# A change to a kernel

A Trainium2 kernel in raw Bass for eight cores. Each change is traced through the code before it is run; then its result is given, and at the end why.

## The inputs

The reference program's inputs, by name, type and shape, before any split over the cores:

~~~text
L0_attn_x: float32 [4, 512, 512]
L0_attn_Wqk_w: float32 [128, 512]
L0_attn_Wqk_b: float32 [128]
L0_attn_Wv_w: float32 [64, 512]
L0_attn_Wv_b: float32 [64]
L0_attn_Wo_w: float32 [512, 64]
L0_attn_Wo_b: float32 [512]
L0_ffn_base_W: float32 [512, 512]
L0_ffn_base_b: float32 [512]
L0_ffn_router_W: float32 [15, 512]
L0_ffn_router_b: float32 [15]
L0_ffn_A: float32 [8, 16, 512]
L0_ffn_B: float32 [8, 512, 16]
L0_ffn_expert_map: int32 [15]
L0_c: float32 [4, 512]
L0_wmod: float32 [512, 3072]
L1_attn_wq: float32 [512, 512]
L1_attn_wk: float32 [512, 128]
L1_attn_wv: float32 [512, 128]
L1_attn_wo: float32 [512, 512]
L1_ffn_W: float32 [512, 512]
L1_ffn_b: float32 [512]
L1_ffn_Wq: float32 [256, 512]
L1_ffn_Wk: float32 [256, 512]
L1_ffn_A: float32 [8, 16, 512]
L1_ffn_Bm: float32 [8, 512, 16]
L1_c: float32 [4, 512]
L1_wmod: float32 [512, 3072]
~~~

## The kernel

This version passes the check below. Parts that the changes do not touch are left out, as marked.

~~~python
import concourse.bass as bass
from concourse import mybir
from contextlib import ExitStack
F32 = mybir.dt.float32
F32R = mybir.dt.float32r
BF16 = mybir.dt.bfloat16
I32 = mybir.dt.int32
ALU = mybir.AluOpType
ACT = mybir.ActivationFunctionType
AX = mybir.AxisListType
CORES = 8
P = 128
D = 512
N = 512
TT = N // P
CH = D // P
OWN = P // 2
NQ = TT * OWN
UT = NQ // P
# ... lines 20 to 23 left out
NMAP = 15
E, R, DK = 8, 16, 32
# ... lines 26 to 32 stand in the diff
STEPS = 4
BLK = 32
STACK = 3 * BLK
JW = 4
HALF = P // 2
# ... lines 38 to 47 stand in the diff
UNIT1 = [(k, kt, pr, n_pr) for kt, pr, n_pr in KM1 for k in range(2)]
NU = len(UNIT1)
# ... lines 50 to 64 stand in the diff
        at[u] = free.pop(0)
        used.append((u, h // HEADS, kt))
        if h % HEADS == HEADS - 1:
            done = [n for n, g, k in used if g == h // HEADS and k == kt]
            used = [e for e in used if e[0] not in done]
            free += [at[n] for n in done]
    return at
SLOT0 = slots0()
def waits0():
    holder, waits = {}, {}
    for u, (h, kt) in enumerate(ORDER0):
        if SLOT0[u] in holder:
            g, k = ORDER0[holder[SLOT0[u]]]
            waits[u] = TT * (g // HEADS) + k
# ... lines 79 to 89 stand in the diff
NORM1 = {16: 0, 28: 1, 40: 2}
RAW1 = {14: 0, 26: 1, 38: 2}
BACK1 = 32
# ... lines 93 to 99 stand in the diff
        n, r = jobs.get(bank, 0), reads_done.get(bank, 0)
        table[job] = (bank, n, r, r + reads)
        jobs[bank], reads_done[bank] = n + 1, r + reads
    add("mod0.0", "A"), add("mod0.1", "T")
    for c, bank in enumerate(("X0", "X1", "X2", "K0")):
        add(f"t0.{c}", bank)
    add("qk0", "K1", 2), add("v0", "K2", 2)
    add("sq0.0", "T"), add("sk0.0", "K1"), add("sk0.1", "K0"), add("sq0.1", "K2")
# ... lines 108 to 117 stand in the diff
    for j, bank in enumerate(("X0", "K1")):
        add(f"ob0.{j}", bank)
    add("mod1.0", "T"), add("mod1.1", "T")
    for q, bank in enumerate(("X1", "X2", "K2", "A")):
        add(f"y0.{q}", bank)
    for c, bank in enumerate(("X0", "K0", "K1", "X1")):
        add(f"t1.{c}", bank)
    add("ar0.0", "X2", 2), add("ar0.1", "K2", 2)
    for q, bank in enumerate(("A", "K1", "K0", "X0")):
        add(f"y1.{q}", bank)
    add("w1", "X1")
    for c, bank in enumerate(("X2", "K2", "X1", "A")):
# ... lines 130 to 146 left out
        bank = ("A", "X2")[quad % 2]
# ... lines 148 to 151 left out
    for u, bank in enumerate(("X0", "X1")):
        add(f"nt1.3.{u}", bank, 2)
    for u, bank in enumerate(("A", "K2")):
        add(f"ob1.1.{u}", bank)
    add("y2.0", "K0"), add("y2.1", "K1")
    add("t3.0", "K2", 2), add("t3.1", "A", 2)
    add("ar1", "X2"), add("s0", "T", 2), add("s1", "X0", 2)
# ... lines 159 to 165 stand in the diff
GATES = (2, 5)
MOD_JOBS = [f"gate{layer}.{GATES.index(kind)}" if kind in GATES else f"mod{layer}.{kind}"
            for layer in range(2) for kind in MOD_ORDER[layer]]
BANKS = ["X0", "X1", "X2", "K0", "K1", "K2", "T", "A"]
def build(nc, t):
    with ExitStack() as ctx:
# ... lines 172 to 176 left out
        xq = sb("xq", [P, UT, D])
        hT = sb("hT", [P, CH, N])
        hTR = sb("hTR", [P, CH, N], F32R)
        hTL = sb("hTL", [P, CH, N], F32R)
        QS = sb("QS", [P, STEPS, REP // 2, TT, 2 * OWN], F32R)
        KS = sb("KS", [P, STEPS, N], F32R)
        PR = sb("PR", [P, 2, PRW])
        strips = sb("strips", [P, TT, KV, STRIP])
# ... lines 185 to 187 left out
        wmod = sb("wmod", [P, RING, CH, D])
        wsum = sb("wsum", [P, 2, D])
        wqk0 = sb("wqk0", [P, CH, P])
        wv0 = sb("wv0", [P, CH, H0 * HD0])
        wo0 = sb("wo0", [H0 * HD0 + 1, D])
# ... lines 193 to 196 left out
        wv1 = sb("wv1", [P, CH, P])
        wq1 = sb("wq1", [P, CH, D])
        wo1 = sb("wo1", [P, CH, D])
# ... lines 200 to 202 left out
        bv = sb("bv", [P, H0 * HD0])
# ... lines 204 to 212 left out
        ident = sb("ident", [P, P])
        identr = sb("identr", [P, P], F32R)
# ... lines 215 to 217 left out
        zeros = sb("zeros", [P, CH])
# ... lines 219 to 227 left out
        silu = sb("silu", [P, 2 * CH])
        modc = sb("modc", [P, 2, 6, CH])
        gsign = sb("gsign", [P, D], BF16)
        gate = sb("gate", [P, 2, D])
# ... lines 232 to 237 left out
        mcol = sb("mcol", [P, 2, 2, 8])
        mpad = sb("mpad", [P, 2, TT, P], F32R)
# ... lines 240 to 251 left out
        QS0 = QS[:, :, :, :, :].rearrange("p g r t n -> p (g r t n)")[:, 0:2 * N].rearrange("p (s n) -> p s n", s=2)
        KS0 = KS[:, 0:2, :]
        part_hi, part_lo = hTR[:, 3, :], hTL[:, 3, :]
# ... lines 255 to 260 left out
        raw0, raw1 = [w[:, :, :].rearrange("p c n -> p (c n)") for w in (wqk0, wv1)]
        oT0 = oT1[0:H0 * HD0 + 1, 0:2, :].rearrange("p a n -> p (a n)")
        hw = oT1[:, 0:2, :].rearrange("p a (t n) -> p (a t) n", t=2)
        hwT = oT1[:, 2:4, :].rearrange("p a (t n) -> p (a t) n", t=2)
        ps = {k: ctx.enter_context(nc.psum_tensor(k, [P, 512], F32)) for k in BANKS}
# ... lines 266 to 272 stand in the diff
        s_init = sem("init")
        s_const = sem("const")
        s_part, s_rows, s_silub = sem("ones_part"), sem("ones_rows"), sem("silu_spread")
        s_silu_e, s_silu = sem("silu_e"), sem("silu")
        s_fours, s_gstep, s_gate = sem("fours_set"), sem("gate_step"), sem("gate_bounded")
        s_wog, s_wg, s_bg = sem("wo_gated"), sem("w_gated"), sem("bias_gated")
# ... lines 279 to 284 left out
        s_mhi, s_mlo = sem("max_high"), sem("max_low")
        s_pv = sem("values_done")
        s_hhi, s_hlo = sem("h_high"), sem("h_low")
# ... lines 288 to 294 stand in the diff
            else:
                eng.wait_ge(s_pv, 2 * TT - 1 + p // TT * (TT - 1) + p % TT + 1 if layer else p + 1)
        def bank(job):
            return ps[JOBS[job][0]]
        def free(eng, job):
            b, _, r, _ = JOBS[job]
            if r:
                eng.wait_ge(read[b], r)
        def filled(eng, job):
            b, n, _, _ = JOBS[job]
            eng.wait_ge(full[b], n + 1)
        def drained(eng, job, short=0):
            b, _, _, r = JOBS[job]
            eng.wait_ge(read[b], r - short)
        def fill(job):
            return full[JOBS[job][0]]
        def drain(job):
            return read[JOBS[job][0]]
# ... lines 313 to 316 left out
        XN_AT = [sum(XN_TILES[:p]) for p in range(5)]
        HT_AT = {1: 0, 3: CH}
        def column_parts(u):
# ... lines 320 to 325 stand in the diff
            def chunks(w):
                return w.rearrange("(c p) n -> p c n", p=P)
            def row_to_all(dst, v, s):
                sp.dma_start(dst, v.rearrange("(a n) -> a n", a=1).to_broadcast([P, v.shape[0]])).then_inc(s, 16)
            def load_mod(layer, i):
                n = 6 * layer + i
                kind = MOD_ORDER[layer][i]
                if n < CHUNKED:
                    for c in range(CH):
# ... lines 335 to 341 stand in the diff
                sp.dma_start(wmod[:, n % RING, :, :], chunks(t[f"wmod{layer}"])[:, :, kind * D:(kind + 1) * D])\
                    .then_inc(ld_mod[n % RING], 16)
            sp.dma_start(c_in[:, :], t["c"]).then_inc(ld["c"], 16)
            sp.dma_start(consts[:, :], t["consts"]).then_inc(ld["consts"], 16)
            for q in range(TT):
                sp.dma_start(x[:, q, :], t["x"][q * P:(q + 1) * P, :]).then_inc(ld[f"x{q}"], 16)
# ... lines 348 to 358 stand in the diff
            sp.dma_start(wB[:, :], t["wB0"]).then_inc(ld["ffn0"], 16)
            row_to_all(bias[:, :], t["bbase"], ld["ffn0"])
            row_to_all(brout[:, :], t["brout"], ld["ffn0"])
            row_to_all(emap[:, :], t["emap"], ld["maps"])
            sp.dma_start(maskq[:, :], t["maskq"]).then_inc(ld["masks"], 16)
            load_mod(0, 5)
# ... lines 365 to 378 stand in the diff
            row_to_all(bias[:, :], t["b1"], ld["bias1"])
            filled(sp, "y1.3")
            sp.dma_start(wB[:, :], t["wB1"]).then_inc(ld["b1"], 16)
            for q in range(TT):
                drained(sp, f"y1.{q}")
            for odd in range(2):
                sp.dma_start(xq[odd * OWN:(odd + 1) * OWN, :, :], x[0:OWN, odd::2, :]).then_inc(ld["xq"], 16)
            load_mod(1, 5)
            filled(sp, "q1.1")
            sp.dma_start(wQK[:, :, :], chunks(t["wQK1"])).then_inc(ld["wqk1"], 16)
            filled(sp, "k1")
            sp.dma_start(wA1[:, :, :], chunks(t["wA1"])).then_inc(ld["a1"], 16)
            for u in range(UT):
                parts = column_parts(u)
                for i, part in enumerate(parts):
                    drained(sp, f"y3.{u}", len(parts) - 1 - i)
                    sp.dma_start(t["out"][u * P:(u + 1) * P, part], xq[:, u, part]).then_inc(ld["out"], 16)
            sp.wait_ge(ld["out"], 16 * (UT + 1))
        @block.gpsimd
        def _(gp):
# ... lines 399 to 417 left out
            def deviation(p, q):
                n = LN_AT[p] + q
                gp.wait_ge(s_stats, n + 1)
                gp.tensor_tensor(vareps[:, q:q + 1], mv[:, q, 1:2], epscol[:, :], ALU.add).then_inc(s_var, 1)
                gp.wait_ge(s_var, n + 1)
                gp.tensor_tensor(rstd[:, q:q + 1], vareps[:, q:q + 1], half[:, :], ALU.pow).then_inc(s_rstd, 1)
                if q == XN_TILES[p]:
                    return
                gp.wait_ge(s_rstd, n + 1)
                gp.tensor_scalar(shifts[:, q:q + 1], mv[:, q, 0:1], rstd[:, q:q + 1], -1.0, ALU.mult, ALU.mult).then_inc(s_shift, 1)
            def gated(w, which, s):
                gp.tensor_tensor(w, w, gate[0:w.shape[0], which, :], ALU.mult).then_inc(s, 1)
            def gated_bias():
                gp.tensor_tensor(gbias[:, :], bias[:, :], gate[:, 1, :], ALU.mult).then_inc(s_bg, 1)
# ... lines 432 to 441 left out
            for a in (1, 2, PICK_HI + 2):
                gp.tensor_copy(pick1[:, :, a:a + 5:4, :], ident[:, :].rearrange("p (i k d) -> p i k d", k=2, d=HD1)).then_inc(s_folded, 1)
            for a in range(2):
                gp.tensor_tensor(folded[:, a, :], ident[:, 0:OWN], ident[:, OWN:P], ALU.add).then_inc(s_folded, 1)
            gp.wait_ge(ld["maps"], 16)
            gp.tensor_copy(emapf[:, :], emap[:, :]).then_inc(s_emap, 1)
# ... lines 448 to 467 stand in the diff
            def low_parts(p, lo, hi, src):
                for c in range(CH):
                    gp.wait_ge(s_hhi, HT_AT[p] + c + 1)
                    gp.tensor_tensor(lo[:, c, :], src[:, c, :], hi[:, c, :].bitcast(F32), ALU.subtract).then_inc(s_hlo, 1)
            low_parts(1, hTL, hTR, hT)
# ... lines 473 to 479 left out
            gp.wait_ge(ld["wqk1"], 16)
# ... lines 481 to 483 left out
            gp.wait_ge(s_gate, 3)
            gp.wait_ge(ld["wo1"], 16 * 4)
# ... lines 486 to 518 left out
        def _(act):
            def modulation(layer, kind):
                job = f"mod{layer}.{kind}"
                filled(act, job)
                act.activation(modc[:, layer, kind, :], bank(job)[:, 0:CH], ACT.Identity, bias=ones[:, 0:1] if kind % 3 else 0.0)\
                    .then_inc(drain(job), 1)
            def modulated(p, c):
                shift, scale = modulated_scale(p // 2, p)
                scale_made(act, p)
                filled(act, f"t{p}.{c}")
                act.activation(hT[:, c, :], bank(f"t{p}.{c}")[:, :], ACT.Identity,
                               scale=scale[:, c:c + 1], bias=shift[:, c:c + 1]).then_inc(drain(f"t{p}.{c}"), 1)
# ... lines 531 to 543 left out
            def copy(dst, job, src):
                act.activation(dst, src, ACT.Copy).then_inc(drain(job), 1)
            def key_stack(layer, job, dst):
                filled(act, job)
                act.activation(dst, bank(job)[:, :], ACT.Identity, bias=ones_rows[:, layer:layer + 1]).then_inc(drain(job), 1)
            act.wait_ge(ld["c"], 16)
            act.activation(c_e[:, :], c_in[:, :], ACT.Exp, scale=-1.0).then_inc(s_silu_e, 1)
            normalised(0, x)
            modulation(0, 0)
            modulation(0, 1)
            for c in (0, 2):
                modulated(0, c)
            filled(act, "qk0")
            act.activation(part_hi, bank("qk0")[:, :], ACT.Identity, bias=bqk).then_inc(drain("qk0"), 1)
# ... lines 558 to 579 stand in the diff
                copy(raw0[:, half], "pv0", bank("pv0")[:, half])
            modulation(0, 3)
            for j in range(2):
                half = slice(j * N // 2, (j + 1) * N // 2)
# ... lines 584 to 590 left out
            act.activation(lg[:, :, 0:NMAP], lg[:, :, 0:NMAP], ACT.Exp).then_inc(s_ex, 1)
# ... lines 592 to 638 left out
            for u in range(UNITS1):
                k, kt, pr, n_pr = UNIT1[u % NU]
# ... lines 641 to 673 left out
        def _(dve):
# ... lines 675 to 687 left out
            def norm(p, tokens, jobs):
                for q in range(LN_TILES[p]):
                    src = tokens[:, q, :]
                    if q in BY_PE.get(p, ()):
                        filled(dve, jobs[q])
                        src = bank(jobs[q])[:, :]
                    elif jobs:
                        if p == 2:
                            dve.wait_ge(s_xb, q + 1)
                        residual(tokens[:, q, :], jobs[q])
                        drained(dve, jobs[q])
                    else:
                        dve.wait_ge(ld[f"x{q}"], 16)
                    statistics(p, q, src)
                if q < XN_TILES[p]:
                    return
                dve.wait_ge(s_rstd, LN_AT[p] + q + 1)
                dve.tensor_scalar(xn[:, q, :], tokens[:, q, :], mv[:, q, 0:1], rstd[:, q:q + 1], ALU.subtract, ALU.mult)\
                    .then_inc(s_xn_last, 1)
            def modulated(p, c, src, dst, job):
                shift, scale = modulated_scale(p // 2, p)
                scale_made(dve, p)
                filled(dve, job)
                dve.tensor_scalar(dst, src, scale[:, c:c + 1], shift[:, c:c + 1], ALU.mult, ALU.add).then_inc(drain(job), 1)
            def maxima_split(n, high, low, m, before):
                if before:
                    filled(dve, before)
                dve.tensor_tensor(high, m, m, ALU.max).then_inc(s_mhi, 1)
                dve.wait_ge(s_mhi, n + 1)
                dve.tensor_tensor(low, m, high.bitcast(F32), ALU.subtract).then_inc(s_mlo, 1)
            def mod_part(layer, kind, c):
                n = 6 * layer + MOD_ORDER[layer].index(kind)
                if n < CHUNKED:
                    dve.wait_ge(ld_first[n][c], 16)
                elif c == 0:
# ... lines 723 to 729 stand in the diff
                    dve.tensor_scalar(wsum[:, turn % 2, :], w, f, None, ALU.mult).then_inc(s_mstep, 1)
                else:
                    dve.wait_ge(s_mstep, (turn - 1) * (CH - 1) + c)
                    dve.scalar_tensor_tensor(out=wsum[:, turn % 2, :], in0=w, scalar=f, in1=wsum[:, turn % 2, :], op0=ALU.mult,
                                             op1=ALU.add).then_inc(s_mstep if c < CH - 1 else s_msum, 1)
# ... lines 735 to 742 stand in the diff
                    dve.wait_ge((s_wog, s_bg)[which], 1)
                if n:
                    dve.wait_ge(s_gate, n)
                dve.tensor_scalar(gsign[:, :], bank(job)[:, :], 0.0, 0.5, ALU.is_ge, ALU.subtract).then_inc(s_gstep, 1)
                dve.wait_ge(s_gstep, n + 1)
                dve.tensor_tensor(g, bank(job)[:, :], gsign[:, :], ALU.mult).then_inc(drain(job), 1)
                drained(dve, job)
                dve.scalar_tensor_tensor(out=g, in0=g, scalar=2 * GATE_MIN, in1=gsign[:, :], op0=ALU.max, op1=ALU.mult)\
                    .then_inc(s_gate, 1)
            dve.wait_ge(s_silu_e, 1)
            dve.tensor_scalar(c_e[:, :], c_e[:, :], 1.0, None, ALU.add).then_inc(s_silu, 1)
            dve.wait_ge(s_silu, 1)
            dve.reciprocal(c_e[:, :], c_e[:, :]).then_inc(s_silu, 1)
            dve.wait_ge(s_silu, 2)
            dve.tensor_tensor(silu[:, :], c_in[:, :], c_e[:, :], ALU.mult).then_inc(s_silu, 1)
            dve.memset(fours[:, :], 4.0).then_inc(s_fours, 1)
            dve.memset(oT0[H0 * HD0:H0 * HD0 + 1, :], 1.0).then_inc(s_const, 1)
            def spread(layer):
# ... lines 761 to 772 stand in the diff
                rows = ident[:, :].rearrange("p (j n) -> p j n", j=heads)[:, :, at:at + 2]
# ... lines 774 to 780 stand in the diff
            filled(dve, "qk0")
            drained(dve, "qk0", 1)
            dve.scalar_tensor_tensor(out=part_lo, in0=bank("qk0")[:, :], scalar=bqk, in1=part_hi.bitcast(F32),
# ... lines 784 to 795 stand in the diff
                filled(dve, job)
                dve.tensor_reduce(mcol[:, h // 2 % 2, h % 2, qt:qt + 1], bank(job)[:, :], AX.X, ALU.max, negate=True)\
                    .then_inc(drain(job), 1)
                if n == TT:
                    filled(dve, "v0")
                    dve.wait_ge(ld["bv"], 16)
                    dve.wait_ge(s_init, 9)
                    for part in range(2):
                        heads = slice(HEADS * part, HEADS * (part + 1))
                        dve.tensor_tensor(strips[:, :, heads, part * HD0:(part + 1) * HD0],
# ... lines 806 to 821 stand in the diff
            dve.tensor_tensor(onehot[:, :, :], emapf[:, None, :].to_broadcast([P, E, NMAP]),
                              eids[:, :, None].to_broadcast([P, E, NMAP]), ALU.is_equal).then_inc(s_onehot, 1)
            dve.wait_ge(s_onehot, 1)
            dve.tensor_tensor(onehot[:, :, :], onehot[:, :, :], onehot[:, :, :], ALU.add).then_inc(s_onehot, 1)
            def sums_inverted(job, rec, sums_at, reads):
                filled(dve, job)
                dve.reciprocal(rec, sums_at).then_inc(drain(job), 1)
                drained(dve, job, reads)
            for j in range(2):
# ... lines 831 to 834 left out
                for i in range(2):
                    b = slice(HEADS * i, HEADS * (i + 1))
                    dve.tensor_tensor(on[:, 2 * j, i * HALF:(i + 1) * HALF].rearrange("p (s j d) -> p s j d", s=2, d=HD0),
                                      src[:, b, 0:SUMS].rearrange("p j (s d) -> p s j d", s=2),
                                      rec[:, b, :].rearrange("p j s -> p s j")[:, :, :, None].to_broadcast([P, 2, HEADS, HD0]), ALU.mult)\
                        .then_inc(drain(job), 1)
# ... lines 841 to 896 left out
            def normalised1(quad, job, first, blocks):
                if quad == 2:
                    filled(dve, "ob1.0")
                turn = (quad + first // 2) % 2
# ... lines 901 to 904 left out
                dve.tensor_tensor(dst, src[:, :, :, 0:HD1], rec[:, :, :, None].to_broadcast([P, 2 * blocks, 2, HD1]), ALU.mult)\
                    .then_inc(drain(job), 1)
            nq = len(QM1)
            dve.wait_ge(s_init, 23)
            for n in range(STEPS * nq):
# ... lines 910 to 913 left out
                for tq in ts:
                    w = (tq + 1) * P
                    at = pr * TT + tq
                    dve.tensor_reduce(mcol[:, g % 2, k, at:at + 1], bank(job)[:, o:o + w], AX.X, ALU.max, negate=True)\
                        .then_inc(drain(job), 1)
                    o += w
                if n == 13:
                    low_part("q1.1", qp_lo[:, 2:4, :], qp_hi[:, 2:4, :])
                if n % (nq // 2) == nq // 2 - 1:
# ... lines 923 to 936 stand in the diff
            for j in range(UT):
                normalised1(3, f"nt1.3.{j}", j * TT // UT, TT // UT)
            dve.wait_ge(ld["xq"], 32)
            norm(3, xq, [f"y2.{u}" for u in range(UT)])
# ... lines 941 to 943 left out
            for c in range(CH):
                drained(dve, f"t3.{c % 2}")
                dve.tensor_copy(h3R[:, c, :], hT[:, c, 0:NQ]).then_inc(s_hhi, 1)
            for u in range(UT):
                drained(dve, f"s{u}", 1)
                dve.tensor_tensor(qk[:, u, :], bank(f"s{u}")[:, E * DK:2 * E * DK], qs[:, u, :], ALU.mult)\
                    .then_inc(drain(f"s{u}"), 1)
# ... lines 951 to 960 left out
            dve.tensor_tensor(hw[:, 0:UT, :].rearrange("p t (e r) -> p (t e) r", e=E),
                              bank("ar1")[:, 0:UT * E * R].rearrange("p (u r) -> p u r", r=R),
                              wexp[:, 0:UT, :].rearrange("p t e -> p (t e)")[:, :, None].to_broadcast([P, UT * E, R]),
                              ALU.mult).then_inc(drain("ar1"), 1)
            for u in range(UT):
                dve.wait_ge(s_xb, TT + u + 1)
                filled(dve, f"y3.{u}")
                for part in column_parts(u):
                    dve.tensor_tensor(xq[:, u, part], xq[:, u, part], bank(f"y3.{u}")[:, part], ALU.add).then_inc(drain(f"y3.{u}"), 1)
        @block.tensor
        def _(pe):
# ... lines 972 to 1002 stand in the diff
                if c == 0:
                    pe.wait_ge(s_silub, CH * (layer + 1))
                    pe.wait_ge(ld_mod[n % RING], 16 * ((n - CHUNKED) // RING + 1))
                    free(pe, job)
# ... lines 1007 to 1013 stand in the diff
                else:
                    pe.wait_ge(s_xn_last, p)
            def keep_clock(job, products):
                free(pe, job)
                for _ in range(products):
                    pe.matmul(bank(job)[:, 0:P], ident[:, :], ident[:, :], start=True, stop=True)
            def turned(p):
                for q in range(TT):
                    keep_clock(IDLE[p][0], IDLE[p][1][q])
                    tile_normalised(p, q)
                    for c in range(CH):
                        job = f"t{p}.{c}"
                        if q == 0:
                            free(pe, job)
# ... lines 1028 to 1035 stand in the diff
                return [pick1[:, i, a:a + 8, :].rearrange("p a d -> p (a d)") for a in at]
            def stack_high(cols, picks, hi, start=True):
# ... lines 1038 to 1040 left out
            def stack(cols, picks, hi, lo, start=True, stop=True):
                stack_high(cols, picks, hi, start)
                return stack_low(cols, picks, lo, stop)
            def query_stack0(g):
                job = f"sq0.{g}"
                free(pe, job)
                stack(bank(job)[:, :], picks0(0, g), part_hi, part_lo).then_inc(fill(job), 1)
            def key_stack(layer, g):
                job = f"sk{layer}.{g}"
                free(pe, job)
                stack(bank(job)[:, :], picks1(g, K_HI, K_LO) if layer else picks0(1, g), part_hi, part_lo).then_inc(fill(job), 1)
            def query_rows1(job, g, i, alone):
                free(pe, job)
                drained(pe, f"q1.{g // 2}")
                for r in (2 * i, 2 * i + 1):
                    mm = stack(bank(job)[:, (r % 2) * NQ:(r % 2 + 1) * NQ], picks1(r, Q_HI, Q_LO), qp_hi[:, g, :], qp_lo[:, g, :],
                               start=alone or r == 2 * i, stop=alone)
                return mm
            def query_stack1(g, i):
# ... lines 1060 to 1066 stand in the diff
                    drained(pe, f"sq0.{g}")
# ... lines 1068 to 1087 stand in the diff
            def values0(g, kt):
                first, last = g == 0 and kt == 0, g == 1 and kt == TT - 1
                if first:
                    drained(pe, "v0")
                    pe.wait_ge(s_init, 11)
                    free(pe, "pv0")
# ... lines 1094 to 1110 stand in the diff
                mm = pe.matmul(bank("qk0")[:, :], wqk0[:, c, :], hT[:, c, :], start=(c == 0), stop=(c == CH - 1))
            mm.then_inc(fill("qk0"), 1)
# ... lines 1113 to 1118 stand in the diff
                                   start=(c == 0), stop=(c == CH - 1))
# ... lines 1120 to 1160 stand in the diff
                for q in range(2):
                    mm = pe.transpose(bank(f"nt0.{j}")[:, q * P:(q + 1) * P], raw0[:, (2 * j + q) * P:(2 * j + q + 1) * P], ident[:, :])
                mm.then_inc(fill(f"nt0.{j}"), 1)
            modulation(0, 4)
            for j in range(2):
# ... lines 1166 to 1170 left out
                mm.then_inc(fill(f"ob0.{j}"), 1)
            pe.wait_ge(s_wog, 1)
            for q in range(TT):
# ... lines 1174 to 1178 left out
                pe.matmul(bank(job)[:, :], oT0[:, q * P:(q + 1) * P], wo0[:, :], start=q not in BY_PE[1], stop=True)\
                    .then_inc(fill(job), 1)
# ... lines 1181 to 1265 left out
            def query_major1(n):
                g, (k, pr, ts) = n // nq, QM1[n % nq]
                job = f"x1.{n}"
                rows, masked = slice(k * HALF, k * HALF + MAX1), slice(k * HALF, (k + 1) * HALF)
# ... lines 1270 to 1276 left out
                for tq in ts:
                    w = (tq + 1) * P
                    pe.matmul(bank(job)[:, o:o + w], QS[rows, g, pr, tq, :], KS[rows, g, 0:w], start=True, stop=False)
                    mm = pe.matmul(bank(job)[:, o + tq * P:o + w], folded[masked, :, :].rearrange("p a n -> p (a n)"), maskb[masked, :],
                                   start=False, stop=True)
                    o += w
                mm.then_inc(fill(job), 1)
# ... lines 1284 to 1290 stand in the diff
                mm.then_inc(fill(job), 1)
            def key_major1(u):
                g, i = u // NU, u % NU
                k, kt, pr, n_pr = UNIT1[i]
                rows = slice(k * HALF, (k + 1) * HALF)
# ... lines 1296 to 1301 left out
                pe.matmul(dst[:, :, 0, :].rearrange("p r (a n) -> p r a n", a=2), maskb[rows, :],
                          folded[rows, None, :, :].to_broadcast([HALF, n_pr, 2, OWN]), start=False, stop=True).then_inc(fill(job), 1)
# ... lines 1304 to 1425 left out
def kernel(**inputs):
# ... lines 1427 to 1460 left out
    for core in range(CORES):
        b, side = core // 2, core % 2
# ... lines 1463 to 1479 left out
    return np.stack(samples, axis=0)
~~~

## The check

Each version is built for the chip and then run in the instruction-level simulator with its race detector on. The run must end, and the outputs must be finite and agree with the reference within bounds. A version can fail by a data race, a semaphore race, a deadlock, NaN or inf, wrong values, a read of memory that it has not written, or a refusal by the build. The simulator fills memory that was never written with NaN and refuses most reads of bytes that still belong to an earlier tile. The race detector takes semaphore waits and drains, with what follows from them, as order. Queue order serves between TensorE's matmuls and transposes, except in the row-tile case below; on another engine it does not order a compute instruction's write after an earlier compute instruction's read, whatever the distance. It also counts as data races, when nothing orders them, two engines on one PSUM bank and 32-partition quadrant, reads included; two matmuls from different row tiles of one tiling mode into one bank and quadrant; and two Pool instructions in which different Q7 cores both read or both write the same 16 partitions, the cores being counted from each operand's start partition. A wait on an engine's compute instruction covers its earlier compute instructions. Most reads of SBUF or PSUM bytes last written under another tensor's name are refused, padding included.

## Change 1, to the kernel above

~~~diff
--- before.py
+++ after.py
@@ -26,7 +26,6 @@
 LORA_SCALE0 = 2.0
 RING = 4
 CHUNKED = 2
-DIRECT = (0,)
 WIDE = (2, 3, 8, 9)
 H0, HD0 = 8, 8
 KV, REP, HD1 = 8, 4, 16
@@ -38,10 +37,11 @@
 STRIP = 32
 SUMS = 16
 SLOTS = 10
+SLOTS0 = 18
 K_HI, Q_HI, Q_LO, K_LO = 0, 1, 9, 11
 PICK_HI, PICK_LO = 9, 10
 HEADS = 4
-MAX0, MAX1 = 3 * HD0, 3 * HD1
+MAX0, MAX1 = 0, 3 * HD1
 KW = [NQ - OWN * kt for kt in range(TT)]
 PRW = REP * sum(KW)
 KM1 = [(0, 0, 1), (1, 0, 1), (0, 1, 1), (1, 1, 1), (2, 0, 2), (3, 0, 2)]
@@ -50,15 +50,11 @@
 UNITS1 = STEPS * NU
 QM1 = [(k, pr, ts) for pr in range(2) for ts in ((3,), (2, 0), (1,)) for k in range(2)]
 UNITS0 = H0 * TT
-ORDER0 = [(4 * g + j, kt) for g in range(2) for j in range(2) for kt in range(TT)]
-ORDER0 = [(4 * g + h, kt) for g in range(2) for part in ([(j, kt) for j in range(2) for kt in range(TT)],
-                                                        [(2 + j, kt) for kt in range(TT) for j in range(2)]) for h, kt in part]
-MX0 = [(0, 0, 1), (0, 1, 1), (0, 2, 2), (1, 0, 2), (1, 2, 2)]
-MX0_BEFORE = {2: 1, 7: 2, 14: 3, 22: 4}
-MX0_FROM = {0: 0, 4: 1, 8: 2, 16: 3, 24: 4}
+ORDER0 = [(h, kt) for h in range(H0) for kt in range(TT)]
+LEAD0 = 7
 LAG = 2
 def slots0():
-    free, at, used, ready = list(range(SLOTS)), {}, [], []
+    free, at, used, ready = list(range(SLOTS0)), {}, [], []
     for u, (h, kt) in enumerate(ORDER0):
         if not free:
             free, ready = ready, []
@@ -79,11 +75,10 @@
         holder[SLOT0[u]] = u
     return waits
 WAIT0 = waits0()
-PV_AT0 = {ORDER0.index((4 * g + 3, kt)): (g, kt) for g in range(2) for kt in range(TT)}
+PV_AT0 = {14: (0, 0), 16: (0, 1), 18: (0, 2), 20: (0, 3), 29: (1, 0), 30: (1, 1), 31: (1, 2), 32: (1, 3)}
 PV_AT1 = {5: 0, 7: 1, 9: 2, 11: 3}
-GATE0_LEAD = {1: 0, 3: 1, 4: 2, 5: 3}
-GATE0_UNITS = {19: 0, 20: 1, 21: 2, 22: 3}
-GATE0_DVE = 10
+GATE0_UNITS = {23: 0, 24: 1, 25: 2, 26: 3}
+GATE0_DVE = 7
 GATE1_LEAD = {2: 0, 4: 1, 6: 2, 7: 3}
 GATE1_UNITS = {33: 0, 34: 1, 35: 2, 36: 3}
 GATE1_DVE = 18
@@ -93,7 +88,7 @@
 BETWEEN1 = [(0, "q", 2), (1, "q", 3), (2, "mx", 0, 1), (4, "sk", 1, 2), (5, "sq", 2, 0), (6, "sq", 2, 1),
             (9, "mx", 1, 0), (10, "sk", 1, 3), (11, "sq", 3, 0), (12, "sq", 3, 1), (14, "mx", 1, 1), (21, "mx", 2, 0), (26, "mx", 2, 1),
             (33, "mx", 3, 0), (38, "mx", 3, 1), (43, "mod", 1, 3), (47, "mod", 1, 4)]
-MOD_ORDER = [[0, 1, 2, 5, 3, 4], [0, 1, 2, 5, 3, 4]]
+MOD_ORDER = [[0, 1, 5, 2, 3, 4], [0, 1, 2, 5, 3, 4]]
 def job_table():
     table, jobs, reads_done = {}, {}, {}
     def add(job, bank, reads=1):
@@ -104,14 +99,14 @@
     for c, bank in enumerate(("X0", "X1", "X2", "K0")):
         add(f"t0.{c}", bank)
     add("qk0", "K1", 2), add("v0", "K2", 2)
-    add("sq0.0", "T"), add("sk0.0", "K1"), add("sk0.1", "K0"), add("sq0.1", "K2")
+    add("sq0.0", "T"), add("sk0.0", "K1"), add("sk0.1", "T"), add("sq0.1", "T")
     for n in range(STEPS * 2 * TT):
         add(f"x0.{n}", f"X{n % 3}")
         add(f"e0.{n}", f"K{n % 3}")
-    add("gate0.0", "A")
-    for i in range(len(MX0)):
-        add(f"mx0.{i}", "T")
-    add("gate0.1", "X2")
+    add("gate0.1", "A")
+    for h in range(H0):
+        add(f"mx0.{h}", "T")
+    add("gate0.0", "X2")
     add("pv0", "A", 2), add("mod0.3", "T"), add("mod0.4", "T")
     for j, bank in enumerate(("K2", "K0")):
         add(f"nt0.{j}", bank, 3)
@@ -159,7 +154,7 @@
     add("y3.0", "X1"), add("y3.1", "K0", 2), add("w3", "K1")
     return table
 def ahead0(unit):
-    return min(UNITS0, 10 + unit + (unit >= 7))
+    return min(UNITS0, LEAD0 + 1 + unit + min(2, (unit + 1) // 2))
 def ahead1(unit):
     return min(STEPS * len(QM1), 10 + unit + unit // 4)
 JOBS = job_table()
@@ -266,7 +261,7 @@
         full = {k: sem(f"full_{k}") for k in BANKS}
         read = {k: sem(f"read_{k}") for k in BANKS}
         ld = {k: sem(f"ld_{k}") for k in ("c", "x0", "x1", "x2", "x3", "consts", "qkv0", "wo0", "ffn0", "wbase",
-                                          "kvq1", "wo1", "w1", "wqk1", "a1", "b1", "bias1", "xq", "out", "bv", "maps", "masks")}
+                                          "kvq1", "wo1", "w1", "wqk1", "a1", "b1", "bias1", "xq", "out", "bv", "wv0", "maps", "masks")}
         ld_mod = [sem(f"ld_mod{n}") for n in range(RING)]
         ld_first = [[sem(f"ld_first{n}_{c}") for c in range(CH)] for n in range(CHUNKED)]
         s_mstep, s_msum = sem("mod_step"), sem("mod_summed")
@@ -288,7 +283,7 @@
         s_step, s_lg, s_ex, s_qs = sem("router_step"), sem("logits"), sem("expert_exp"), sem("expert_q")
         s_hw = sem("expert_weighted")
         def sums(n):
-            return sum(m not in DIRECT + WIDE for m in range(n + 1))
+            return sum(m not in WIDE for m in range(n + 1))
         def values_done(eng, layer, p):
             if p % TT == TT - 1 and (layer or p == 2 * TT - 1):
                 filled(eng, f"pv1.{p // TT}" if layer else "pv0")
@@ -320,6 +315,9 @@
             return [slice(0, D // 2), slice(D // 2, D)] if u == UT - 1 else [slice(0, D)]
         def slot(n):
             return PR[:, :, :].rearrange("p a n -> p (a n)")[:, n * N:(n + 1) * N]
+        def slot0(u):
+            n = SLOT0[u] - SLOTS
+            return slot(SLOT0[u]) if n < 0 else (wo1, wq1)[n // CH][:, n % CH, :]
         block = ctx.enter_context(nc.Block())
         @block.sync
         def _(sp):
@@ -335,7 +333,7 @@
                         sp.dma_start(wmod[:, n, c, :], t["wmod0"][c * P:(c + 1) * P, kind * D:(kind + 1) * D])\
                             .then_inc(ld_first[n][c], 16)
                     return
-                if n - RING in DIRECT + WIDE:
+                if n - RING in WIDE:
                     filled(sp, MOD_JOBS[n - RING])
                 elif n >= RING:
                     sp.wait_ge(s_msum, sums(n - RING))
@@ -348,11 +346,11 @@
             load_mod(0, 0)
             load_mod(0, 1)
             sp.dma_start(wqk0[:, :, :], chunks(t["wqk0"])).then_inc(ld["qkv0"], 16)
-            sp.dma_start(wv0[:, :, :], chunks(t["wv0"])).then_inc(ld["qkv0"], 16)
+            load_mod(0, 2)
+            sp.dma_start(wv0[:, :, :], chunks(t["wv0"])).then_inc(ld["wv0"], 16)
             row_to_all(bv[:, :], t["bv0"], ld["bv"])
-            load_mod(0, 2)
+            load_mod(0, 3)
             sp.dma_start(wo0[:, :], t["wo0"]).then_inc(ld["wo0"], 16)
-            load_mod(0, 3)
             sp.dma_start(wbase[:, :, :], chunks(t["wbase"])).then_inc(ld["wbase"], 16)
             load_mod(0, 4)
             sp.dma_start(war[:, :, :], chunks(t["war"])).then_inc(ld["ffn0"], 16)
@@ -365,14 +363,15 @@
             for i in range(3):
                 load_mod(1, i)
             sp.dma_start(wk1[:, :, :], chunks(t["wk1"])).then_inc(ld["kvq1"], 16)
+            sp.dma_start(wv1[:, :, :], chunks(t["wv1"])).then_inc(ld["kvq1"], 16)
+            load_mod(1, 3)
+            load_mod(1, 4)
+            filled(sp, "pv0")
             sp.dma_start(wq1[:, :, :], chunks(t["wq1"])).then_inc(ld["kvq1"], 16)
-            sp.dma_start(wv1[:, :, :], chunks(t["wv1"])).then_inc(ld["kvq1"], 16)
             wo_rows = t["wo1"].rearrange("(pr a half p) n -> pr p half a n", pr=2, a=2, half=2)
             for pr in range(2):
                 for half in range(2):
                     sp.dma_start(wo1[pr * HALF:(pr + 1) * HALF, 2 * half:2 * half + 2, :], wo_rows[pr, :, half]).then_inc(ld["wo1"], 16)
-            load_mod(1, 3)
-            load_mod(1, 4)
             sp.wait_ge(s_wlo, CH)
             sp.dma_start(wbase[:, :, :], chunks(t["wW1"])).then_inc(ld["w1"], 16)
             sp.wait_ge(s_bg, 1)
@@ -448,20 +447,20 @@
             gp.wait_ge(ld["masks"], 16)
             gp.tensor_copy(maskb[:, :], maskq[:, :]).then_inc(s_maskb, 1)
             gp.wait_ge(s_gate, 1)
-            gp.wait_ge(ld["wo0"], 16)
-            gated(wo0[:, :], 0, s_wog)
-            gp.wait_ge(s_gate, 2)
             gp.wait_ge(ld["wbase"], 16)
             gp.wait_ge(ld["ffn0"], 16 * 4)
             for c in range(CH):
                 gated(wbase[:, c, :], 1, s_wg)
             gp.wait_ge(s_wg, CH)
             high(wbase, w_hi, s_whi)
-            for q in range(TT):
-                deviation(1, q)
             low(wbase, w_hi, w_lo, 0, s_whi, s_wlo)
             gated(wB[:, :], 1, s_wg)
             gated_bias()
+            gp.wait_ge(s_gate, 2)
+            gp.wait_ge(ld["wo0"], 16)
+            gated(wo0[:, :], 0, s_wog)
+            for q in range(TT):
+                deviation(1, q)
             filled(gp, "pv0")
             gp.memset(strips[:, :, :, SUMS:SUMS + 1], 1.0).then_inc(s_init, 1)
             gp.memset(mpad[:, :, :, :].rearrange("p b t n -> p (b t n)").bitcast(F32), 0.0).then_inc(s_init, 1)
@@ -558,22 +557,22 @@
             act.wait_ge(s_rows, 2)
             key_stack(0, "sk0.0", KS0[:, 0, :])
             key_stack(0, "sk0.1", KS0[:, 1, :])
-            def maxima0(i):
-                g, j, n = MX0[i]
-                rows = slice(BLK * j, BLK * (j + n))
-                job = f"mx0.{i}"
+            filled(act, "sq0.1")
+            copy(QS0[:, 1, :], "sq0.1", bank("sq0.1")[:, :])
+            def maxima0(h):
+                g, j = h // HEADS, h % HEADS
+                rows = slice(BLK * j, BLK * j + 2)
+                job = f"mx0.{h}"
                 filled(act, job)
                 copy(QS0[rows, g, :], job, bank(job)[rows, :])
             maxima0(0)
-            filled(act, "sq0.1")
-            copy(QS0[:, 1, :], "sq0.1", bank("sq0.1")[:, :])
             for u in range(UNITS0):
-                if u in MX0_BEFORE:
-                    maxima0(MX0_BEFORE[u])
+                if u % TT == TT - 1 and u < UNITS0 - 1:
+                    maxima0(u // TT + 1)
                 if u in WAIT0:
                     values_done(act, 0, WAIT0[u])
                 filled(act, f"e0.{u}")
-                act.activation(slot(SLOT0[u]), bank(f"e0.{u}")[:, :], ACT.Exp).then_inc(drain(f"e0.{u}"), 1)
+                act.activation(slot0(u), bank(f"e0.{u}")[:, :], ACT.Exp).then_inc(drain(f"e0.{u}"), 1)
             filled(act, "pv0")
             for j in range(2):
                 half = slice(j * N // 2, (j + 1) * N // 2)
@@ -723,7 +722,7 @@
                     dve.wait_ge(ld_mod[n % RING], 16 * ((n - CHUNKED) // RING + 1))
                 w, f = wmod[:, n % RING, c, :], silu[:, layer * CH + c:layer * CH + c + 1]
                 turn = sums(n)
-                before = [m for m in range(n) if m not in DIRECT + WIDE and sums(m) == turn - 2]
+                before = [m for m in range(n) if m not in WIDE and sums(m) == turn - 2]
                 if c == 0:
                     if before:
                         filled(dve, MOD_JOBS[before[0]])
@@ -735,8 +734,8 @@
             def modulation(layer, kind):
                 for c in range(CH):
                     mod_part(layer, kind, c)
-            def bounded_gate(layer, which):
-                job, n = f"gate{layer}.{which}", 2 * layer + which
+            def bounded_gate(layer, which, turn):
+                job, n = f"gate{layer}.{which}", 2 * layer + turn
                 g = gate[:, which, :]
                 filled(dve, job)
                 if layer:
@@ -761,12 +760,17 @@
                 for c in range(CH):
                     dve.tensor_scalar(silub[:, c, :], fours[:, :], silu[:, layer * CH + c:layer * CH + c + 1], None, ALU.mult)\
                         .then_inc(s_silub, 1)
+            norm(0, x, None)
+            dve.wait_ge(s_silu, 3)
+            modulation(0, 0)
+            modulation(0, 1)
+            for c in (1, 3):
+                modulated(0, c, bank(f"t0.{c}")[:, :], hT[:, c, :], f"t0.{c}")
             dve.wait_ge(s_fours, 1)
-            dve.wait_ge(s_silu, 3)
             spread(0)
             dve.wait_ge(s_init, 7)
             dve.tensor_copy(identr[:, :], ident[:, :]).then_inc(s_const, 1)
-            for side, wide, a in ((0, 0, 0), (0, 0, 1), (0, 1, 2), (1, 0, 1), (1, 0, 2), (1, 1, 0)):
+            for side, wide, a in ((0, 0, 1), (0, 0, 2), (0, 1, 3), (1, 0, 2), (1, 0, 3), (1, 1, 1)):
                 dve.tensor_copy(pick0[:, side, :, wide, :, a, :],
                                 ident[:, side * HALF:(side + 1) * HALF].rearrange("p (g j d) -> p g j d", j=HEADS, d=HD0)).then_inc(s_const, 1)
             for layer, (heads, at) in enumerate(((HEADS, MAX0), (2, MAX1))):
@@ -774,22 +778,15 @@
                 dve.tensor_reduce(ones_part[:, layer, 0:heads], rows, AX.X, ALU.add).then_inc(s_part, 1)
                 dve.wait_ge(s_part, layer + 1)
                 dve.tensor_reduce(ones_rows[:, layer:layer + 1], ones_part[:, layer, 0:heads], AX.X, ALU.add).then_inc(s_rows, 1)
-            norm(0, x, None)
-            modulation(0, 1)
-            for c in (1, 3):
-                modulated(0, c, bank(f"t0.{c}")[:, :], hT[:, c, :], f"t0.{c}")
             filled(dve, "qk0")
             drained(dve, "qk0", 1)
             dve.scalar_tensor_tensor(out=part_lo, in0=bank("qk0")[:, :], scalar=bqk, in1=part_hi.bitcast(F32),
                                      op0=ALU.add, op1=ALU.subtract).then_inc(drain("qk0"), 1)
             filled(dve, "sq0.0")
             dve.tensor_copy(QS0[:, 0, :], bank("sq0.0")[:, :]).then_inc(drain("sq0.0"), 1)
-            def split0(i):
-                g, j, n = MX0[i]
-                pads = mpad[:, i % 2, :, :].rearrange("p t (j x) -> p j t x", x=BLK)[:, j:j + n]
-                first = HEADS * g + j
-                maxima_split(i, pads[:, :, :, MAX0], pads[:, :, :, MAX0 + 1], mcol[:, first // 2 % 2, first % 2:first % 2 + n, 0:TT],
-                             f"mx0.{i - 2}" if i >= 2 else None)
+            def split0(h):
+                pads = mpad[:, h % 2, :, BLK * (h % HEADS):BLK * (h % HEADS) + 2]
+                maxima_split(h, pads[:, :, 0], pads[:, :, 1], mcol[:, h // 2 % 2, h % 2, 0:TT], f"mx0.{h - 2}" if h >= 2 else None)
             for n in range(UNITS0):
                 h, qt = n // TT, n % TT
                 job = f"x0.{n}"
@@ -806,16 +803,16 @@
                                           bank("v0")[:, 0:TT * H0 * HD0].rearrange("p (t h d) -> p t h d", t=TT, h=H0)[:, :, heads],
                                           bv[:, None, :].rearrange("p a (h d) -> p a h d", h=H0)[:, :, heads].to_broadcast([P, TT, HEADS, HD0]),
                                           ALU.add).then_inc(drain("v0"), 1)
-                if qt == TT - 1 and h in (0, 1, 3, 5, 7):
+                if qt == TT - 1:
                     for last in range(n - 2, n + 1):
                         drained(dve, f"x0.{last}")
-                    split0((0, 1, 3, 5, 7).index(h))
+                    split0(h)
                 if n == GATE0_DVE:
-                    bounded_gate(0, 0)
-            bounded_gate(0, 1)
+                    bounded_gate(0, 1, 0)
+            bounded_gate(0, 0, 1)
             modulation(0, 3)
             modulation(0, 4)
-            filled(dve, "gate0.1")
+            filled(dve, "gate0.0")
             spread(1)
             dve.wait_ge(s_emap, 1)
             dve.wait_ge(s_init, 20)
@@ -923,14 +920,14 @@
                     drained(dve, f"x1.{n - 1}")
                     drained(dve, f"x1.{n}")
                     pads = mpad[:, pr, :, :].rearrange("p t (k x) -> p k t x", x=HALF)
-                    maxima_split(len(MX0) + 2 * g + pr, pads[:, :, :, MAX1], pads[:, :, :, MAX1 + 1],
+                    maxima_split(H0 + 2 * g + pr, pads[:, :, :, MAX1], pads[:, :, :, MAX1 + 1],
                                  mcol[:, g % 2, :, pr * TT:(pr + 1) * TT], f"mx1.{g - 1}.{pr}" if g else None)
                 if n == GATE1_DVE:
-                    bounded_gate(1, 0)
+                    bounded_gate(1, 0, 0)
                 if n == 40:
                     normalised1(0, "nt1.0", 0, TT)
             normalised1(1, "nt1.1", 0, TT)
-            bounded_gate(1, 1)
+            bounded_gate(1, 1, 1)
             modulation(1, 3)
             modulation(1, 4)
             normalised1(2, "nt1.2", 0, TT)
@@ -972,31 +969,11 @@
             def modulation(layer, kind):
                 job = f"mod{layer}.{kind}"
                 n = MOD_JOBS.index(job)
-                if n in DIRECT:
-                    direct(n, job)
-                    return
                 pe.wait_ge(s_msum, sums(n))
                 free(pe, job)
                 for m in range(CH):
                     mm = pe.matmul(bank(job)[:, m:m + 1], wsum[:, sums(n) % 2, m * P:(m + 1) * P], ones[:, 0:1], start=True, stop=True)
                 mm.then_inc(fill(job), 1)
-            def direct_part(n, job, c):
-                if c == 0:
-                    pe.wait_ge(s_silu, 3)
-                    free(pe, job)
-                    pe.matmul(bank(job)[:, 0:CH], ident[:, :], zeros[:, 0:CH], start=True, stop=False)
-                if n < CHUNKED:
-                    pe.wait_ge(ld_first[n][c], 16)
-                elif c == 0:
-                    pe.wait_ge(ld_mod[n % RING], 16 * ((n - CHUNKED) // RING + 1))
-                for m in range(CH):
-                    mm = pe.matmul(bank(job)[:, m:m + 1], wmod[:, n % RING, c, m * P:(m + 1) * P], silu[:, c:c + 1],
-                                   start=False, stop=(c == CH - 1 and m == CH - 1))
-                if c == CH - 1:
-                    mm.then_inc(fill(job), 1)
-            def direct(n, job):
-                for c in range(CH):
-                    direct_part(n, job, c)
             def gate_part(layer, which, c):
                 job = f"gate{layer}.{which}"
                 n = MOD_JOBS.index(job)
@@ -1007,7 +984,7 @@
                 mm = pe.matmul(bank(job)[:, :], silub[:, c, :], wmod[:, n % RING, c, :], start=(c == 0), stop=(c == CH - 1))
                 if c == CH - 1:
                     mm.then_inc(fill(job), 1)
-            IDLE = {0: ("v0", (0, 1, 1, 0)), 1: ("ar0.0", (3, 2, 2, 0)), 2: ("k1", (0, 0, 0, 3))}
+            IDLE = {0: ("v0", (0, 3, 3, 3)), 1: ("ar0.0", (3, 2, 2, 0)), 2: ("k1", (0, 0, 0, 3))}
             def tile_normalised(p, q):
                 if q < XN_TILES[p]:
                     pe.wait_ge(s_xn, XN_AT[p] + q + 1)
@@ -1028,8 +1005,6 @@
                         mm = pe.transpose(bank(job)[:, q * P:(q + 1) * P], xn[:, q, c * P:(c + 1) * P], ident[:, :])
                         if q == TT - 1:
                             mm.then_inc(fill(job), 1)
-                    if p == 0 and q < TT - 1:
-                        direct_part(0, "mod0.0", q)
             def picks0(side, g):
                 return [pick0[:, side, g, wide].rearrange("p j a d -> p (j a d)") for wide in range(2)]
             def picks1(i, *at):
@@ -1060,7 +1035,7 @@
                 query_rows1(f"sq1.{g}.{i}", g, i, True).then_inc(fill(f"sq1.{g}.{i}"), 1)
             def query_major0(n):
                 h, qt = n // TT, n % TT
-                g, rows = h // HEADS, slice(h % HEADS * BLK, h % HEADS * BLK + MAX0)
+                g, rows = h // HEADS, slice(h % HEADS * BLK, (h % HEADS + 1) * BLK)
                 job = f"x0.{n}"
                 if n % (HEADS * TT) == 0:
                     drained(pe, f"sk0.{g}")
@@ -1068,20 +1043,19 @@
                 free(pe, job)
                 pe.matmul(bank(job)[:, :], QS0[rows, g, qt * P:(qt + 1) * P], KS0[rows, g, :], start=True, stop=True)\
                     .then_inc(fill(job), 1)
-            def maxima_turned0(i):
-                job, g = f"mx0.{i}", MX0[i][0]
+            def maxima_turned0(h):
+                job = f"mx0.{h}"
+                pe.wait_ge(s_mlo, h + 1)
                 free(pe, job)
-                stack(bank(job)[:, :], picks0(0, g), part_hi, part_lo, stop=False)
-                pe.wait_ge(s_mlo, i + 1)
                 for qt in range(TT):
-                    mm = pe.matmul(bank(job)[:, qt * P:(qt + 1) * P], mpad[:, i % 2, qt, :], identr[:, :], start=False, stop=(qt == TT - 1))
+                    mm = pe.matmul(bank(job)[:, qt * P:(qt + 1) * P], mpad[:, h % 2, qt, :], identr[:, :], start=True, stop=True)
                 mm.then_inc(fill(job), 1)
             def key_major0(u):
                 h, kt = ORDER0[u]
                 g, rows = h // HEADS, slice(h % HEADS * BLK, (h % HEADS + 1) * BLK)
                 job = f"e0.{u}"
-                if u in MX0_FROM:
-                    drained(pe, f"mx0.{MX0_FROM[u]}")
+                if kt == 0:
+                    drained(pe, f"mx0.{h}")
                 free(pe, job)
                 pe.matmul(bank(job)[:, :], KS0[rows, g, kt * P:(kt + 1) * P], QS0[rows, g, :], start=True, stop=True)\
                     .then_inc(fill(job), 1)
@@ -1094,17 +1068,17 @@
                 for j in range(HEADS):
                     u = ORDER0.index((HEADS * g + j, kt))
                     drained(pe, f"e0.{u}")
-                    mm = pe.matmul(bank("pv0")[j * STRIP:(j + 1) * STRIP, :], strips[:, kt, HEADS * g + j, :], slot(SLOT0[u]),
+                    mm = pe.matmul(bank("pv0")[j * STRIP:(j + 1) * STRIP, :], strips[:, kt, HEADS * g + j, :], slot0(u),
                                    start=first, stop=last)
                 mm.then_inc(fill("pv0") if last else s_pv, 1)
             pe.wait_ge(s_init, 6)
-            keep_clock("v0", 12)
+            keep_clock("v0", 32)
             turned(0)
-            direct_part(0, "mod0.0", TT - 1)
+            modulation(0, 0)
             keep_clock("v0", 4)
             modulation(0, 1)
-            keep_clock("v0", 12)
-            pe.wait_ge(ld["qkv0"], 16 * 2)
+            keep_clock("v0", 8)
+            pe.wait_ge(ld["qkv0"], 16)
             free(pe, "qk0")
             for c in range(CH):
                 drained(pe, f"t0.{c}")
@@ -1113,6 +1087,7 @@
             def value_block0(kt):
                 w = H0 * HD0
                 if kt == 0:
+                    pe.wait_ge(ld["wv0"], 16)
                     free(pe, "v0")
                 for c in range(CH):
                     mm = pe.matmul(bank("v0")[:, kt * w:(kt + 1) * w], hT[:, c, kt * P:(kt + 1) * P], wv0[:, c, :],
@@ -1120,41 +1095,41 @@
                 if kt == TT - 1:
                     mm.then_inc(fill("v0"), 1)
             pe.wait_ge(s_const, 8)
-            value_block0(0)
             first = [("sq0.0", picks0(0, 0)), ("sk0.0", picks0(1, 0))]
+            gate_part(0, 1, 0)
             drained(pe, "qk0", 1)
             for job, picks in first:
                 free(pe, job)
                 stack_high(bank(job)[:, :], picks, part_hi)
+            gate_part(0, 1, 1)
             drained(pe, "qk0")
             for job, picks in first:
                 stack_low(bank(job)[:, :], picks, part_lo).then_inc(fill(job), 1)
-            value_block0(1)
+            gate_part(0, 1, 2)
+            value_block0(0)
             for n in range(ahead0(-1)):
                 query_major0(n)
                 if n == 0:
+                    gate_part(0, 1, 3)
+                elif n <= 3:
+                    value_block0(n)
+                if n == 1:
                     key_stack(0, 1)
-                elif n in (2, 3):
-                    value_block0(n)
-                elif n == 6:
+                elif n == 4:
                     query_stack0(1)
-                if n in GATE0_LEAD:
-                    gate_part(0, 0, GATE0_LEAD[n])
             maxima_turned0(0)
             for u in range(UNITS0):
-                if u in MX0_BEFORE:
-                    maxima_turned0(MX0_BEFORE[u])
+                if u % TT == TT - 1 and u < UNITS0 - 1:
+                    maxima_turned0(u // TT + 1)
                 key_major0(u)
                 for n in range(ahead0(u - 1), ahead0(u)):
                     query_major0(n)
-                if u - LAG in PV_AT0:
-                    values0(*PV_AT0[u - LAG])
-                if u in GATE0_UNITS:
-                    gate_part(0, 1, GATE0_UNITS[u])
-            modulation(0, 3)
-            for u in range(UNITS0 - LAG, UNITS0):
                 if u in PV_AT0:
                     values0(*PV_AT0[u])
+                if u in GATE0_UNITS:
+                    gate_part(0, 0, GATE0_UNITS[u])
+            modulation(0, 3)
+            values0(*PV_AT0[UNITS0])
             for j in range(2):
                 drained(pe, "pv0", 1 - j)
                 free(pe, f"nt0.{j}")
@@ -1284,7 +1259,7 @@
             def maxima_turned1(g, pr):
                 job = f"mx1.{g}.{pr}"
                 query_rows1(job, g, pr, False)
-                pe.wait_ge(s_mlo, len(MX0) + 2 * g + pr + 1)
+                pe.wait_ge(s_mlo, H0 + 2 * g + pr + 1)
                 dst = bank(job)[:, :].rearrange("p (a t n) -> p t a n", a=2, t=TT)
                 for tq in range(TT):
                     mm = pe.matmul(dst[:, tq], mpad[:, pr, tq, :], identr[:, :].rearrange("p (a n) -> p a n", a=2), start=False, stop=(tq == TT - 1))
~~~

### Trace

1. The diff, in order.
- Constants: `DIRECT` goes; `SLOTS0 = 18`; `MAX0` 24 to 0; `ORDER0` becomes head-major; `LEAD0 = 7`.
- `PV_AT0`, `GATE0_UNITS`, `GATE0_DVE`, `MOD_ORDER[0]` change; `MX0*` and `GATE0_LEAD` go.
- Job table: `sk0.1` and `sq0.1` move to bank T; gate0.1 takes A before eight `mx0.h` on T; gate0.0 takes X2.
- `ahead0`, `sums`, semaphore `ld["wv0"]`, helper `slot0` (slots 10 to 17 in `wo1`, `wq1`).
- sync: load order; `wq1`, `wo1` loads behind `filled(sp, "pv0")`.
- gpsimd: `wbase` gated first, `wo0` second, `deviation(1, q)` last.
- act: `sq0.1` copy moved, `maxima0(h)` writes two rows.
- vector: `modulation(0, 0)` added, picks shifted, `split0` per head, gate order.
- tensor: direct path removed, gate parts, value blocks, `maxima_turned0`, `PV_AT0` uses.

2. Slots. Eighteen slots, and `slot0(u)` maps 10..13 to `wo1[:, 0..3, :]`, 14..17 to `wq1[:, 0..3, :]`; each is [P, 512] F32 if the tiles are F32. The `sb` default dtype is in left-out lines, and `PR` shares it, so the matmul operands `strips` and `slot0(u)` have one dtype as before. Who else writes `wo1`, `wq1`? The loads now follow `filled(sp, "pv0")`, the last values matmul, which reads every slot; ACT's writes precede that through the `drained(pe, e0.u)` waits. The later Pool gating waits `ld["wo1"]` at 64. Order holds.

3. Slot reuse. `slots0` frees a set when the fourth head of a group passes with the same kt. Head-major: units 0..15 are group 0; done (0,kt) at u=12,13,14,15. Units 0..17 take slots 0..17 if `free` starts with 18; u=12 adds four slots, either to `free` or `ready`; u=16,17 take 16,17 and the set freed at 12..15 serves 18..31 (16 slots, 14 needed). Units 18..21 reuse the four slots of kt=0, 22..25 of kt=1, 26..29 of kt=2, 30 and 31 of kt=3. The partly shown code adds to `free` directly, so the refill order is the same either way. `WAIT0[18] = 0`, `WAIT0[22] = 1`, `WAIT0[26] = 2`, `WAIT0[30] = 3`, perhaps also on the ones between. `values_done(act, 0, p)` waits `s_pv >= p+1`.

4. Does this deadlock? ACT at unit 18 needs values0(0,0), issued by PE in the `PV_AT0` step at u=14, after `key_major0(14)`. That values0 drains e0.0, e0.4, e0.8, e0.12, all before 18. u=16: kt 1 needs e0.13; u=18: kt 2 needs e0.14; u=20: kt 3 needs e0.15. ACT unit 22 needs kt=1 (PE u=16), unit 26 kt=2 (u=18), unit 30 kt=3 (u=20). PE runs ahead of ACT by the three K banks: `e0.n` on K(n%3) needs e0.(n-3) drained. PE at u=20 needs e0.17 only. No cycle. Group 1: u=29 needs e0.28 (kt 0 of head 7); u=30 needs e0.29; u=31 needs e0.30; the last, `PV_AT0[UNITS0] = PV_AT0[32] = (1, 3)`, needs e0.31. The key 32 exists. The order of calls is 0,0 .. 1,3, so `s_pv` counts 1..7 and pv0 fills last.

5. Lead. `ahead0(-1) = 7+1-1+min(2,0) = 7`; ahead0(0)=8+min(2,0)=8; ahead0(1)=9+1=10; ahead0(2)=10+1=11; ahead0(3)=11+2=13; then 10+u; ahead0(22)=32. x0.n sits on X(n%3), drained by DVE. During the lead x0.0..x0.6: x0.3 needs x0.0 read by DVE; fine once DVE is at that loop. Then `maxima_turned0(0)` waits s_mlo 1, after x0.3 on DVE. At u=3, `maxima_turned0(1)` needs `s_mlo >= 2`, after DVE n=7: x0.7 is issued at u=0. At u=7, head 2 needs x0.11: ahead0(6)=16. Head 7 at u=27 needs x0.31, issued by u=22. Good.

6. DVE gates: `GATE0_DVE = 7` waits gate0.1 on A; PE issues its parts before and in the lead, part 3 after `query_major0(0)`. No dependence on later work: part waits `s_silub` and `ld_mod[2]`. `MOD_ORDER[0]` index of kind 5 is 2, n=2 in `WIDE` (2,3,8,9); kind 2 is n=3. `MOD_JOBS[2]` is "gate0.1", `MOD_JOBS[3]` "gate0.0", consistent. Layer 1 indices 2 and 3 are n=8, 9. gate0.0 on X2 is listed after all x0; x0.29 is the last on X2 and drains at DVE n=29 (plus no later reads). PE at u=23 has issued x0.31 (ahead0(22)=32). Fine. `bounded_gate(0, 1, 0)`: `which` 1, n=0; with layer 0 it has no extra waits; then turn 1 waits `s_gate >= 1`. `gate[:, 1]` first, gate 0 second; Pool's `s_gate 1` gates `wbase`, `s_gate 2` gates `wo0`. Matches.

7. load_mod(0,5) is n=5, slot 1, waits `s_msum >= sums(1)`; sums(0)=1, sums(1)=2. load_mod(0,4): n=4, waits `sums(0)=1`. PE `modulation` waits `s_msum >= sums(n)`: mod0.0 needs 1, wsum[:, 1]; mod0.1 needs 2, wsum[:, 0]; mod0.3 n=4: 3. DVE: turn 3 has `before` with sums 1: m in (0,), fine; turn 2 looks for sums(m)=0: none as n=0 gives 1. `s_mstep` wait `(turn-1)*3 + c`: turn 1, c=1 waits 1. Consistent. `wsum` turn 3 waits mod0.0 filled.
Can sync block? load_mod(0,4) needs s_msum 1, from DVE after `norm(0)` with x0..3 loaded earlier in the queue, and `ld_first`. The x loads and mod 0 come before it. The `wv0`, `wo0`, `wbase` loads need nothing. But load_mod(1,3) (n=9, slot 1) waits `sums(5)=4`: DVE's modulation(0,4), and load_mod(1,4) n=10 waits n-RING=6 → `sums(6)=5`: modulation(1,0). These now come before `filled(sp, "pv0")` and the `wq1`, `wo1` loads; modulation(1,0) lies in lines left out, in the DVE stream after `spread(1)`. Nothing in the printed modulation path depends on those later loads, so the queue moves on.

8. Head layout. `MAX0 = 0`: rows 0 and 1 of each 32-row block hold high and low maxima. Queries put high parts at a=1,2 and low at 3; keys high at 2,3 and low at 1: products q_hi·k_lo, q_hi·k_hi, q_lo·k_hi. `ones_rows` gives 1 at rows 0,1 of the key. `query_major0` now contracts 32 rows, including a=0. Are those rows zero in `QS0` then? The sq0 stack has no pick there, provided `pick0` starts zeroed (its memset is left out, but a=3 had to be zero for the 32-row `key_major0`). `s_const` reaches 1 + 1 + 6 = 8, as PE waits.

9. Does ACT overwrite rows 0,1 while a query matmul reads them? `maxima0(h)` follows `filled(mx0.h)`, which follows `s_mlo >= h+1`, which follows DVE's `drained` on x0.4h+1..4h+3, each read behind its matmul. TensorE completes in order by the Trainium skill's TensorE page, so all four reads precede. The write starts at partition 0, 32, 64 or 96. `key_major0` waits `drained(mx0.h)` at kt=0. The DVE copy of sq0.0 precedes through PE's wait on it.

10. `mpad[:, h % 2]` keeps the columns of head h-2. They land on other rows of bank T, and ACT copies only head h's two. Rewriting waits `filled(mx0.{h-2})`. `mcol` of head h is rewritten by head h+4; the `s_mhi` wait in split0(h+1) covers split0(h)'s low subtract first. For layer 1 the base is H0 = 8, and `s_mlo` has then counted 8.

11. Bank T: sq0.0 (DVE), sk0.1, sq0.1 (ACT), mx0.0..7 (ACT), mod0.3. PE issues in that order (key_stack at n=1, query_stack at n=4), each behind `free`; ACT reads sk0.0, sk0.1, sq0.1, mx0.0. Group 1 queries start at n=16 and wait both. Bank K2: v0 is filled at n=3 of the lead; DVE reads it at n=4, and e0.2 waits both reads. Bank A: gate0.1 drains at DVE n=7, before pv0 at u=14.

12. DVE start: `norm(0)`, modulations, then `modulated` waits t0.c. PE `turned(0)` needs the tiles normalised, then `s_msum` 1 and 2, both earlier on DVE. `spread(0)` and the picks follow, and PE waits them only after qk0. `spread(1)` waits gate0.0, the last reader of `silub`; PE order covers gate0.1.

13. Pool: `deviation(1, q)` now follows `gated(wo0)`, which y0 needs, so no cycle. `w_hi` and `w_lo` are now written after gate turn 0, during attention; their allocation is left out, so nothing printed shows an overlap. The exact `kvq1` waits are left out too.

14. Forecast: no printed line gives a fault. The riskiest new access is exp output in `wo1` and `wq1`, overwritten later by DMA; `filled(sp, "pv0")` closes it. What remains open includes the early `w_hi` write and unseen `kvq1` counts. A pass is expected.

Verdict before the run: it passes the check (chance of passing: 77 in 100).

### Result

The version passed the check. It also gave the right result on a Trainium2 chip.

## Why change 1 passed

A near version failed with a data race:

~~~text
PsumBankConflict: PSUM bank conflict (core 0): Activation READ(K0) and the earlier PE WRITE(K0) both use PSUM bank 3, partitions 0-31, and nothing orders them: the earlier instruction is PE instruction #161 and engine Activation is only synchronized with PE instructions through #151.
Prior Instruction I-1657 :  PE Matmult wait:S[read_K0]>=7 out=[dt.float32@K0_set:[[512, 128], [1, 512]]] in=[dt.float32r@QS_set+393216:[[4096, 32], [1, 512]], dt.float32r@KS_set+196992:[[2048, 32], [1, 128]]] start_tensor_calc=True stop_tensor_calc=True tile_size=(32, 128) tile_position=(96, 0)  update:S[full_K0]++1
[cut]
~~~

From that version to this one (the hunks that bear on the fault; 8 others are left out):

~~~diff
--- before.py
+++ after.py
@@ -100,5 +100,5 @@
         add(f"t0.{c}", bank)
     add("qk0", "K1", 2), add("v0", "K2", 2)
-    add("sq0.0", "T"), add("sk0.0", "K1"), add("sk0.1", "K0"), add("sq0.1", "K2")
+    add("sq0.0", "T"), add("sk0.0", "K1"), add("sk0.1", "T"), add("sq0.1", "T")
     for n in range(STEPS * 2 * TT):
         add(f"x0.{n}", f"X{n % 3}")
@@ -558,4 +558,6 @@
             key_stack(0, "sk0.0", KS0[:, 0, :])
             key_stack(0, "sk0.1", KS0[:, 1, :])
+            filled(act, "sq0.1")
+            copy(QS0[:, 1, :], "sq0.1", bank("sq0.1")[:, :])
             def maxima0(h):
                 g, j = h // HEADS, h % HEADS
@@ -564,12 +566,8 @@
                 filled(act, job)
                 copy(QS0[rows, g, :], job, bank(job)[rows, :])
+            maxima0(0)
             for u in range(UNITS0):
-                if u % TT == 0:
-                    maxima0(u // TT)
-                if u == 1:
-                    key_stack(0, "sk0.1", KS0[:, 1, :])
-                elif u == 2:
-                    filled(act, "sq0.1")
-                    copy(QS0[:, 1, :], "sq0.1", bank("sq0.1")[:, :])
+                if u % TT == TT - 1 and u < UNITS0 - 1:
+                    maxima0(u // TT + 1)
                 if u in WAIT0:
                     values_done(act, 0, WAIT0[u])
~~~

The riskiest place is the bank bookkeeping around `sk0.1` and `sq0.1`, which the change moves to T, the bank of the maxima. `free` waits for a total of reads, so each read in the table must be incremented exactly once. Here ACT drains `sk0.1` once, by the single `key_stack(0, "sk0.1", KS0[:, 1, :])`, and `sq0.1` once, before `maxima0(0)`; both sit on T, in the order in which PE fills them.

The near version kept that `key_stack` line and also ran `if u == 1:` `key_stack(0, "sk0.1", ...)`, with the job on K0: one drain too many. The message's write has tile position (96, 0) and `wait:S[read_K0]>=7`. The table count of 7 is `t0.3`, `sk0.1`, `e0.0`, `e0.3`, `e0.6`, `e0.9`, `e0.12`, so the write is `e0.15`. The surplus increment supplies 7 once `e0.9` is read, so PE may write while ACT reads `e0.12` (likely the read; its line is cut). The PSUM page names a bank shared by two engines in one quadrant as a collision; the message applies it. The deciding rule, one drain per counted read, comes from the code.

`slot0`'s use of `wo1` and `wq1` is closed by `filled(sp, "pv0")`.

The trace in hindsight. The forecast was right. Step 11 comes nearest to deciding it: it lists T's jobs from `sq0.0` to `mod0.3`, and ACT's reads, in order, each once. It does not state that a doubled drain would break `free`, and step 14 names the weight-buffer reuse as riskiest instead. Two sentences are false, though neither changes a conclusion. Step 4 says that PE at u=20 needs `e0.17` only: `key_major0(20)` has kt=0, so it also waits for `mx0.5`, which ACT reads after `e0.18`; there is still no cycle. Step 2 says that the last values matmul reads every slot: it reads one, and TensorE's in-order completion covers the earlier values matmuls. Recounts agree: `ahead0` gives 7, 8, 10, 11, 13 and reaches 32 at u=22; `sums` gives 1, 2, 3, 4, 5 for n=0, 1, 4, 5, 6; `s_const` reaches 8. Step 3 calls `slots0` partly shown, but the listing and the diff together print all of it, and its slots recount as stated. Step 7 rests partly on the unprinted `modulation(1, 0)`, step 8 on the unprinted zeroing of `pick0`, step 13 on the unseen place of `w_hi` and the `kvq1` waits. The pass settles those doubts for the simulator, and the correct chip run agrees.

To carry over. When a change moves a bank's reader to another place on an engine whose waits count reads cumulatively, check that the old call is gone and that each table entry is drained exactly as often as it declares. A surplus drain frees the bank one job early, possibly many jobs later.
